# A change to a kernel

A Trainium2 kernel in raw Bass. Each change is traced through the code before it is run; then its result is given, and at the end why.

## The inputs

From the reference program:

~~~python
kernel_name = 'mk_decoder_postln_d2_seqx_r4_7a6aaf'
~~~

The reference program's inputs, by name, type and shape:

~~~text
x: float32 [8, 256, 256]
ctx_1024: float32 [8, 256, 256]
itok_BxSx64_0_2047: int32 [8, 256, 64]
mask_SxS_bc0: bool [256, 256]
L0_attn_w_qkv: float32 [768, 256]
L0_attn_w_o: float32 [256, 256]
L0_xattn_Wq: float32 [256, 256]
L0_xattn_Wk: float32 [256, 256]
L0_xattn_Wv: float32 [256, 256]
L0_xattn_hist_W: float32 [256, 512]
L0_xattn_hist_b: float32 [512]
L0_xattn_hist_ln_g: float32 [512]
L0_xattn_hist_ln_b: float32 [512]
L0_xattn_ctx_W1: float32 [512, 128]
L0_xattn_ctx_b1: float32 [128]
L0_xattn_ctx_W2: float32 [128, 1]
L0_xattn_ctx_b2: float32 [1]
L0_xattn_kg_W1: float32 [512, 256]
L0_xattn_kg_b1: float32 [256]
L0_xattn_kg_ln_g: float32 [256]
L0_xattn_kg_ln_b: float32 [256]
L0_xattn_kg_W2: float32 [256, 144]
L0_xattn_kg_b2: float32 [144]
L0_xattn_proj_W: float32 [256, 256]
L0_xattn_proj_b: float32 [256]
L0_ffn_norm1_w: float32 [256]
L0_ffn_norm2_w: float32 [256]
L0_ffn_Wq: float32 [256, 256]
L0_ffn_Wdkv: float32 [128, 256]
L0_ffn_Wuk: float32 [256, 128]
L0_ffn_Wuv: float32 [256, 128]
L0_ffn_Wo: float32 [256, 256]
L0_ffn_ln_g: float32 [128]
L0_ffn_ln_b: float32 [128]
L0_ffn_gate_w: float32 [4, 256]
L0_ffn_gate_b: float32 [4]
L0_ffn_W1: float32 [4, 1024, 256]
L0_ffn_b1: float32 [4, 1024]
L0_ffn_W2: float32 [4, 256, 1024]
L0_ffn_b2: float32 [4, 256]
L1_attn_qkv_w: float32 [768, 256]
L1_attn_qkv_b: float32 [768]
L1_attn_w1w: float32 [64, 256]
L1_attn_w2w: float32 [64, 256]
L1_attn_r1w: float32 [64, 256]
L1_attn_r2w: float32 [64, 256]
L1_attn_memv_w: float32 [256, 256]
L1_attn_memv_b: float32 [256]
L1_attn_memg_w: float32 [16, 256]
L1_attn_memg_b: float32 [16]
L1_attn_mem_scale: float32 [16]
L1_attn_iter_mix: float32 []
L1_attn_out_w: float32 [256, 256]
L1_attn_out_b: float32 [256]
L1_attn_decay_logits: float32 [16]
L1_xattn_W_q: float32 [256, 256]
L1_xattn_W_kv_down: float32 [128, 256]
L1_xattn_W_kv_up: float32 [512, 128]
L1_xattn_W_out: float32 [256, 256]
L1_ffn_W_Q: float32 [256, 256]
L1_ffn_W_K: float32 [256, 256]
L1_ffn_W_O: float32 [256, 256]
L1_ffn_W_inv: float32 [256, 256]
L1_ffn_V_fwd: float32 [8, 256, 64]
L1_ffn_W_fwd: float32 [8, 256, 64]
L1_ffn_U_fwd: float32 [8, 256, 64]
L1_ffn_b_fwd: float32 [8, 256]
L1_ffn_V_inv: float32 [8, 256, 64]
L1_ffn_W_inv_exp: float32 [8, 256, 64]
L1_ffn_U_inv: float32 [8, 256, 64]
L1_ffn_b_inv: float32 [8, 256]
L1_ffn_router_w1: float32 [256, 256]
L1_ffn_router_b1: float32 [256]
L1_ffn_router_w2: float32 [8, 256]
L1_ffn_router_b2: float32 [8]
L1_ffn_alpha_bi: float32 []
L1_ffn_expert_bias: float32 [8]
~~~

## The kernel

This version passes the check below. Parts that the changes do not touch are left out, as marked.

~~~python
from contextlib import ExitStack
from dataclasses import dataclass
import numpy as np
import concourse.bass as bass
from concourse import mybir
F32 = mybir.dt.float32
BF16 = mybir.dt.bfloat16
I32 = mybir.dt.int32
ALU = mybir.AluOpType
ACT = mybir.ActivationFunctionType
AX = mybir.AxisListType
P = 128
B, T, D = 8, 256, 256
TT = T // P
# ... lines 15 to 18 left out
NE, HID = 4, 1024
# ... lines 20 to 28 left out
LAY0 = [("wv", 512), ("wo", 512), ("xqkv", KT * 768), ("xproj", 512), ("mq", 512), ("mqs", 512), ("muks", D), ("mdkv", KT * LAT), ("mukv", 512),
        ("mo", 512), ("gate", KT * NE), ("w1w", KT * 64), ("w2w", KT * 64),
# ... lines 31 to 51 left out
class Group:
    batches: tuple
    first_tile: int
    tiles: int
    room: int
def grouped(parts):
    groups, tile = [], 0
    for part in parts:
        n = len(part) * T
        tiles = (n + NE * (P - 1)) // P
        groups.append(Group(tuple(part), tile, tiles, n // P))
        tile += tiles
    return groups
class Steps:
    def __init__(self, eng, own, count=None):
        self.eng, self.own, self.count, self.open = eng, own, {} if count is None else count, {}
    def post(self, ins, sem=None):
# ... lines 69 to 72 left out
        self.open[sem.name] = (sem, n)
        return ins
    def settle(self):
        for sem, n in self.open.values():
            self.eng.wait_ge(sem, n)
        self.open = {}
# ... lines 79 to 137 left out
def decoder(nc, x, ctxT, itok, hist, lay0, lay1, const, negm, feat, gate_d, kern_d, x4_d, q_d, k_d, out):
    with ExitStack() as ctx:
# ... lines 140 to 142 left out
        def S(name):
            if name not in names:
                names[name] = stages[-1].enter_context(nc.semaphore(name))
            return names[name]
# ... lines 147 to 159 left out
        queued = [S("gathered")] + [S(f"scattered{g}") for g in range(3)]
# ... lines 161 to 211 left out
        KC = haloU[:].rearrange("p h s c -> p (h s c)").rearrange("p (k a t) -> p k a t", k=KT, a=3)
# ... lines 213 to 234 left out
        Zg, Yt, YL = [Zb[0], Zb[1], Yb[0]], [Yb[1], held[0]], held[1]
# ... lines 236 to 303 left out
        def tiles(src):
# ... lines 305 to 374 left out
        def weave(main, n_main, aside, n_aside):
            done = 0
            for i in range(n_main):
                next(main)
                while done * n_main < (i + 1) * n_aside:
                    next(aside)
                    done += 1
        def braid(main, n_main, asides):
            done = [0] * len(asides)
            for i in range(n_main):
                if main is not None:
                    next(main)
                for j, (steps, n) in enumerate(asides):
                    while done[j] * n_main < (i + 1) * n:
                        next(steps)
                        done[j] += 1
        def alone(steps, n):
            for _ in range(n):
                next(steps)
        ORDER = [8 * k + 2 * j + e for k in range(KT) for e in range(2) for j in range(4)]
        PAIRS = H // 2
        def score_banks(mode):
            return {"conv": [SM[0], SM[1]], "near": [SM[0], SM[1], SC], "causal": [SM[0], SM[1], SC],
                    "tally": [SM[0], SM[1]], "count": [SM[0], SM[1]]}[mode]
        def causal_like(mode):
            return mode in ("causal", "tally", "near")
        def flip_lag(mode):
            return 1 if mode in ("near", "causal", "tally") else 2
# ... lines 403 to 406 left out
        def attention_pe(pe, mode, inst, nth, hs, KFd, between=None):
# ... lines 408 to 430 left out
            def scores(i):
# ... lines 432 to 434 left out
                if mode == "near" and i in (0, PAIRS // 2):
                    pe.wait_ge(S("kc_ready"), nth * 15 + (6 if i == 0 else 15))
                taps = range(3) if mode == "near" else (1,)
                for t in range(TT):
                    cols = P if half and t == 0 else T
                    o = region(mode, t) * T
                    for a in taps:
                        for s, h in pair:
                            keys = KC[strip(h), h // 8, a, 0:cols] if mode == "near" else KFd[strip(h), h // 8, 0:cols]
                            pe.matmul(banks[s % NB][:, o:o + cols], query(h, t, a), keys,
# ... lines 445 to 586 left out
                    act.activation(hs.queries[:, e, k, 1:T + 1], src[:, k, 1:T + 1], ACT.Copy,
                                   scale=factors[:, e:e + 1]).then_inc(hs.asked, 1)
        def attention_dve(dve, st, mode, inst, nth, hs, counts=None, between=None):
            base = inst * H
            banks = score_banks(mode)
            NB = len(banks)
            def mask_scores(s):
                if s >= 2:
                    dve.wait_ge(S("scores_ready"), base + s - 1)
                dve.wait_ge(S("raw_ready"), s + 1)
                st.post(dve.tensor_tensor(AM[s % 2][:, :, 1:T + 1], two(SC), notmask[:], ALU.mult), S("masked"))
            def near_diagonals(s):
                dve.wait_ge(S("scores_ready"), base + s + 1)
                dve.wait_ge(S("diag_ready"), nth * H + s + 1)
                blk = banks[s % NB][:, P - 1:3 * P]
                st.post(dve.tensor_tensor(blk, blk, diagonal(s), ALU.add), S("diag_used"))
                st.settle()
            def row_max(s):
                dve.wait_ge(S("scores_ready"), base + s + 1)
                st.post(dve.tensor_reduce(negmax[:, ORDER[s], :], two(banks[s % NB]), AX.X, ALU.max, negate=True), S("max_ready"))
            def weight(s):
                h = ORDER[s]
                n = base + s
                dve.wait_ge(S("exp_done"), n + 1)
                for t in range(TT):
                    st.post(dve.scalar_tensor_tensor(PR[n % 4][:, t, :], PR[n % 4][:, t, :], 1.0, counts[:, t, :],
                                                     ALU.mult, ALU.mult, accum_out=rsum[:, t, h:h + 1]), S("weighted"))
            lag = 1 if mode == "conv" else 0
            for i in range(attention_slots(mode)):
                for s in (2 * i, 2 * i + 1):
                    if mode == "conv" and s < H:
                        mask_scores(s)
                    if mode == "near" and s < H:
                        near_diagonals(s)
                    if lag <= s < H + lag:
                        row_max(s - lag)
                if mode == "count" and 1 <= i <= PAIRS:
                    weight(2 * i - 2)
                    weight(2 * i - 1)
                if between is not None:
                    between(i)
                if i == attention_slots(mode) - 1:
                    dve.wait_ge(S("exp_done"), base + H)
                    st.settle()
                    st.post(dve.reciprocal(hs.rinv[:], rsum[:]), S("rinv_ready"))
                yield
        def scale_dve(dve, st, ring, inst):
            bank = ring.take(dve)
            ring.release(st, dve.tensor_copy(rT[:], bank[0:H, 0:T]))
            yield
            bank = ring.take(dve)
            dve.wait_ge(oa_free, inst + 1)
            ring.release(st, dve.tensor_tensor(YT[:], two(bank), YT[:], ALU.mult))
            yield
        def idle(n):
            for _ in range(n):
                yield
        def clear_block(queued=()):
            sems = [s for s in names.values() if s not in queued]
            with nc.Block() as block:
                @block.sync
                def _(sp):
                    for s in sems[0::5]:
                        sp.sem_clear(s)
                @block.scalar
                def _(act):
                    for s in sems[1::5]:
                        act.sem_clear(s)
                @block.vector
                def _(dve):
                    for s in sems[2::5]:
                        dve.sem_clear(s)
                @block.gpsimd
                def _(pool):
                    for s in queued:
                        pool.dma_reset(range(s.num, s.num + 1))
                        pool.sem_clear(s)
                    for s in sems[3::5]:
                        pool.sem_clear(s)
                @block.tensor
# ... lines 667 to 673 stand in the diff
        HX = [PRS[:, n * 512:(n + 1) * 512].rearrange("p (k t) -> p k t", k=KT) for n in range(B)]
        EH = [big[:, i * 512:(i + 1) * 512] for i in range(4)]
        EHT = [big[:, 2048 + i * 1024:3072 + i * 1024].rearrange("p (k t) -> p k t", k=4) for i in range(2)]
        EG = [arena[:, RES + n * 1024:RES + (n + 1) * 1024].rearrange("p (t f) -> p t f", t=TT) for n in range(B)]
        A1 = [Y[:, i, :] for i in range(2)]
        GROUPS = ((0, 5), (5, 8))
        AWR = [Z[0:g1 - g0, i, :] for i, (g0, g1) in enumerate(GROUPS)]
        AWS = [small[0:g1 - g0, 8 + 4 * i:12 + 4 * i] for i, (g0, g1) in enumerate(GROUPS)]
        AWC = [XT[:, 0, 128 * i:128 * i + TT * (g1 - g0) ** 2].rearrange("p (t n) -> p t n", t=TT) for i, (g0, g1) in enumerate(GROUPS)]
        CCR = [(X if i else ZT)[0:g1 - g0].rearrange("p k t -> p (k t)") for i, (g0, g1) in enumerate(GROUPS)]
        LG = [SC, SM[1]]
        W2P = small[:, 100:116]
        KP = X2[0:B, 0, :]
        KG = X2[0:B, 1, :]
        KPT = YT[:, 0, 0:2 * B].rearrange("p (k b) -> p k b", k=2)
        K2 = YT[0:B, 1, 0:144]
        K2v = K2.rearrange("b (h n) -> b h n", n=9)
        KH = YT[0:H, 0, 64:64 + 72].rearrange("h (b n) -> h b n", b=B)
        PICK = Xin[0:B].rearrange("b t d -> b (t d)")
        PICK2 = CT[0:B].rearrange("b t d -> b (t d)")
        def pick(b):
            src = PICK if b < 4 else PICK2
            return src[:, b % 4 * P:(b % 4 + 1) * P]
        open_stage()
        with nc.Block() as block:
            hx = Ring([PJ[0], PJ[1], SM[0]], [S(f"hx_full{i}") for i in range(3)], [S(f"hx_free{i}") for i in range(3)])
            ht = Ring(PT, [S(f"ht_full{i}") for i in range(2)], [S(f"ht_free{i}") for i in range(2)])
            a1 = Ring([OA], [S("a1_full")], [S("a1_free")])
            ring = Ring(PJ, pj_full, pj_free)
            @block.sync
            def _(sp):
                w = HIST_AT["ctx_W1"][0]
                sp.dma_start(arena[:, HIST0:HIST0 + w], hist[:, 0:w]).then_inc(S("hist_w_in"), 16)
                sp.dma_start(HX[0], ctxT[0]).then_inc(S("ctx_in0"), 16)
                sp.dma_start(arena[:, HIST0 + w:HIST0 + HIST_N], hist[:, w:HIST_N]).then_inc(S("hist_in"), 16)
                sp.dma_start(HX[1], ctxT[1]).then_inc(S("ctx_in1"), 16)
                sp.dma_start(const_sb[:], const).then_inc(S("const_in"), 16)
                for n in range(2, B):
                    sp.dma_start(HX[n], ctxT[n]).then_inc(S(f"ctx_in{n}"), 16)
                sp.dma_start(mask_in, negm).then_inc(S("mask_in"), 16)
                sp.dma_start(arena[:, 0:RES], lay0[:, 0:RES]).then_inc(S("lay0_in"), 16)
                sp.wait_ge(S("zeroed"), 1)
                for rows_d in rows_of:
                    n = rows_d.shape[0] // P
                    sp.dma_start(rows_d.rearrange("(r p) d -> p r d", p=P), zeros.unsqueeze(1).broadcast_to([P, n, D])).then_inc(S("rows_clear"), 16)
                sp.wait_ge(S("mask_in"), 16)
                sp.wait_ge(S("lay0_in"), 16)
                sp.wait_ge(S("rows_clear"), 16 * len(rows_of))
                sp.wait_ge(S("flag_ready"), 1)
            @block.tensor
            def _(pe):
                W = k3(hist_w("hist_W"), KT)
                def project(n, t):
                    if t == 0:
                        pe.wait_ge(S(f"ctx_in{n}"), 16)
                    bank = hx.claim(pe)
                    for k in range(KT):
                        ins = pe.matmul(bank[:], HX[n][:, k, t * P:(t + 1) * P], W[:, k, :], start=k == 0, stop=k == 1)
                    hx.fill(ins)
                def turn(n):
                    pe.wait_ge(S("gelu_done"), TT * (n + 1))
                    for c2 in range(2):
                        bank = ht.claim(pe)
                        for cc in range(2):
                            for t in range(TT):
                                f = (2 * c2 + cc) * P
                                ins = pe.transpose(bank[:, cc * T + t * P:cc * T + (t + 1) * P], EG[n][:, t, f:f + P], ident)
                        ht.fill(ins)
                def hidden(n):
                    ht.moved(pe)
                    bank = a1.claim(pe)
                    for k in range(4):
                        ins = pe.matmul(bank[:, 0:T], k3(hist_w("ctx_W1"), 4)[:, k, :], EHT[n % 2][:, k, :],
                                        start=k == 0, stop=k == 3)
                    a1.fill(ins)
                def logit(n):
                    i = 0 if n < GROUPS[0][1] else 1
                    g0, g1 = GROUPS[i]
                    pe.wait_ge(S("a1_free"), n + 1)
                    if n == 0:
# ... lines 754 to 757 left out
                for n in range(B + 3):
                    if 0 <= n - 2 < B:
# ... lines 760 to 762 left out
                        turn(n - 2)
# ... lines 764 to 959 left out
            def _(act):
# ... lines 961 to 990 left out
                for j, bank in enumerate((SM[0], SM[1], SC)):
# ... lines 992 to 1011 left out
        def turn(pe, bank, src):
# ... lines 1013 to 1023 left out
        def open_pe(pe, i, bp):
# ... lines 1025 to 1046 left out
            bp.fill(turn(pe, bp.claim(pe), Xs[i % 2]), "act")
# ... lines 1048 to 1084 left out
        def keys_pe(pe, mode, i, bp):
# ... lines 1086 to 1091 left out
            if mode == "near":
# ... lines 1093 to 1102 left out
        def keys_act(act, sa, mode, i, b, bp):
# ... lines 1104 to 1112 left out
            if mode == "near":
# ... lines 1114 to 1117 left out
        def keys_dve(dve, st, mode, i, b, bp):
# ... lines 1119 to 1138 left out
            if mode == "near":
                dve.wait_ge(NEAR.asked, 4 * i + 1)
                for j, (i0, i1) in enumerate(((0, 1), (0, 2), (1, 2))):
                    st.post(dve.tensor_tensor(NP[j], QF[:, :, i0:i0 + T], KF[:, :, i1:i1 + T], ALU.mult), S("products"))
            yield
            if mode == "near":
# ... lines 1145 to 1152 left out
            if mode == "near":
# ... lines 1154 to 1158 left out
            if mode == "near":
# ... lines 1160 to 1167 left out
            if mode == "near":
# ... lines 1169 to 1184 left out
        def near_pool(pool, ps, mode, i):
# ... lines 1186 to 1215 left out
            for slot in range(attention_slots(mode)):
                for s in (2 * slot, 2 * slot + 1):
                    if s < H:
                        diagonal_rows(s) if mode == "near" else band_rows(s)
# ... lines 1220 to 1243 left out
        def join_pe(pe, i, inst, bm):
# ... lines 1245 to 1251 left out
            bm.fill(turn(pe, bm.claim(pe), XM), "dve")
            yield
        def join_dve(dve, st, i, inst, bm):
# ... lines 1255 to 1258 left out
            yield from layernorm_rmsnorm(dve, st, norm_m, token_tiles(X2s[i % 2]), token_tiles(XM), tiles(bank), w0("norm1"), 2 * i + 1, i + 1)
# ... lines 1260 to 1273 left out
        def turn_pe(pe, i, bm):
            bm.fill(row_block(pe, bm.claim(pe), XTm, k3(w0("mdkv"), 2), 0, LAT), "dve")
            yield
            for w in ("mq", "mqs"):
                bm.fill(columns(pe, bm.claim(pe), k3(w0(w), 2), XTm), "dve")
                yield
            pe.wait_ge(S("lat_ready"), 2 * (i + 1))
            bank = bm.claim(pe)
            for t in range(TT):
                ins = pe.transpose(bank[:, t * P:(t + 1) * P], lat[:, t, :], ident)
            bm.fill(ins, "act")
            yield
            for w in (w0("mukv")[:, 0:D], w0("muks")):
                bank = bm.claim(pe)
                for m in range(2):
                    ins = pe.matmul(bank[:, m * T:(m + 1) * T], w[:, m * P:(m + 1) * P], LT, start=True, stop=True)
                bm.fill(ins, "dve")
                yield
            bank = bm.claim(pe)
            for t in range(TT):
                ins = pe.matmul(bank[:, t * D:(t + 1) * D], LT[:, t * P:(t + 1) * P], w0("mukv")[:, D:2 * D],
                                start=True, stop=True)
            bm.fill(ins, "act")
            yield
        def turn_act(act, sm, i, bm):
            yield from idle(3)
            bank = bm.take(act, "act")
            bm.release(sm, act.activation(LT, bank[:, 0:T], ACT.Copy), "act")
            act.wait_ge(S("q_rotated"), i + 1)
            mask_queries(act, QFc, FINE, parq)
            yield
            yield from idle(2)
            if i == 0:
                act.wait_ge(S("values_clear"), 1)
            move_v_act_b(act, sm, bm, VSc)
            yield
        def turn_dve(dve, st, i, bm):
            bank = bm.take(dve, "dve")
            bm.release(st, dve.tensor_copy(lat, two(bank, LAT)), "dve")
            st.settle()
            variance(dve, st, norm_m, token_tiles(lat))
            yield
            def times(w, to):
                bank = bm.take(dve, "dve")
                bm.release(st, dve.tensor_tensor(to, two(bank), w.unsqueeze(1).broadcast_to([P, KT, T]), ALU.mult), "dve")
                st.settle()
            def total(dst):
                return dve.tensor_tensor(dst[:, :, 1:T + 1], dst[:, :, 1:T + 1], Y[:], ALU.add)
            times(w0("cos"), QFc[:, :, 1:T + 1])
            normalized(dve, st, norm_m, token_tiles(lat), token_tiles(lat), 2 * i + 2)
            st.settle()
            for t in range(TT):
                st.post(dve.tensor_tensor(lat[:, t, :], lat[:, t, :], w0("ln_g"), ALU.mult))
            st.settle()
            yield
            times(w0("sin"), Y[:])
            st.post(total(QFc), S("q_rotated"))
            for t in range(TT):
                st.post(dve.tensor_tensor(lat[:, t, :], lat[:, t, :], w0("ln_b"), ALU.add), S("lat_ready"))
            st.settle()
            yield
            yield
            times(w0("cos"), KFc[:, :, 1:T + 1])
            yield
            times(w0("sin"), Y[:])
            st.post(total(KFc), S("k_rotated"))
            st.settle()
            yield
            yield
        def turn_pool(pool, i):
            yield
            root_pool(pool, norm_m, 2 * i + 2)
            yield from idle(TURN - 1)
        def judge_pe(pe, i, inst, bp):
            yield from scaled_out_pe(pe, inst, FINE, bp)
            bank = bp.claim(pe)
            bp.fill(summed(pe, bank, X2s[i % 2], YTc, k3(w0("mo"), 2)), "dve")
            yield
            yield
        def judge_dve(dve, st, q, g, i, inst, bp):
# ... lines 1354 to 1360 stand in the diff
            for t in range(TT):
                st.post(dve.tensor_tensor(Yt[i % 2][:, t, :], bank[:, t * D:(t + 1) * D], X2s[i % 2][:, t, :], ALU.add), S("y_ready"))
            st.settle()
            bp.release(st, dve.memset(small[:, 6:7], 0.0), "dve")
            yield
        def judge_pool(pool, i):
            yield from idle(3)
            root_pool(pool, norm_e, i + 1)
            yield
        def judge_sp(sp, i, b):
            yield from idle(3)
            sp.wait_ge(S("y_ready"), 2 * (i + 1))
            sp.dma_start(x4_d[b].rearrange("o p t d -> (o p) t d"), Yt[i % 2][:]).then_inc(S(f"y_out{i % 2}"), 16)
            yield
        def fine_pe(pe, i, inst):
            pe.wait_ge(S("k_rotated"), i + 1)
            yield from attention_pe(pe, "causal", inst, i, FINE, KFc[:, :, 1:T + 1])
        def move_v_act_b(act, sa, bank_of, dst):
            bank = bank_of.take(act, "act")
            for t in range(TT):
                ins = act.activation(vs_diag(dst, t), head_cols(bank[:, t * D:(t + 1) * D]), ACT.Copy)
                bank_of.release(sa, ins, "act") if t == TT - 1 else sa.post(ins)
        def gate_pe(pe, i, bg):
            pe.wait_ge(S("zn_ready"), 2 * (i + 1))
            bg.fill(turn(pe, bg.claim(pe), Zg[i % len(Zg)]), "act")
            yield
            bank = bg.claim(pe)
            for t in range(TT):
                for k in range(KT):
                    ins = pe.matmul(bank[:, t * NE:(t + 1) * NE], ZT[:, k, t * P:(t + 1) * P],
                                    k3(w0("gate"), 2)[:, k, :], start=k == 0, stop=k == 1)
            bg.fill(ins, "dve")
            yield
            pe.wait_ge(S("onehot_ready"), i + 1)
            bank = bg.claim(pe)
            pe.matmul(bank[:, 0:2 * NE], k3(c("causal"), TT)[:, 0, 0:P], flat(onehot), start=True, stop=False,
                      skip_group_check=True)
            pe.matmul(bank[:, NE:2 * NE], ones[:, 0:P], onehot[:, 0, :], start=False, stop=True, skip_group_check=True)
            pe.matmul(bank[:, 2 * NE:3 * NE], ones[:, 0:P], onehot[:, 0, :], start=True, stop=False, skip_group_check=True)
            bg.fill(pe.matmul(bank[:, 2 * NE:3 * NE], ones[:, 0:P], onehot[:, 1, :], start=False, stop=True,
                              skip_group_check=True), "dve")
            yield
        def gate_act(act, sm, i, bg):
            bank = bg.take(act, "act")
            bg.release(sm, act.activation(ZT[:], two(bank), ACT.Copy), "act")
            yield
            yield
            yield
        first = gate_s[:, 0:NE]
        base = gate_s[:, NE:2 * NE]
        lg = gate_s[:, 8:16].rearrange("p (t e) -> p t e", t=TT)
        top = gate_s[:, 16:18]
        place = gate_s[:, 18:20]
        spot = gate_s[:, 24:32].rearrange("p (t e) -> p t e", t=TT)
        def gate_dve(dve, st, q, i, bg):
            yield
            bank = bg.take(dve, "dve")
            bg.release(st, dve.tensor_tensor(lg, two(bank, NE), w0("gate_b").unsqueeze(1).broadcast_to([P, TT, NE]),
                                             ALU.add), "dve")
            if i == q.batches[0]:
                st.post(dve.tensor_scalar(first, c("iota")[:, 0:NE], float(q.room * P), None, ALU.mult))
                st.post(dve.tensor_scalar(base, c("iota")[:, 0:NE], float(q.room * P), None, ALU.mult))
            st.settle()
            st.post(dve.tensor_reduce(top, lg, AX.X, ALU.max))
            st.settle()
            st.post(dve.tensor_tensor(onehot, lg, top.unsqueeze(2).broadcast_to([P, TT, NE]), ALU.is_equal))
            st.settle()
            st.post(dve.tensor_scalar(left[:, :, 1], onehot[:, :, 0], -1.0, 1.0, ALU.mult, ALU.add))
            st.settle()
            for e in range(1, NE):
                st.post(dve.tensor_tensor(onehot[:, :, e], onehot[:, :, e], left[:, :, e], ALU.mult),
                        S("onehot_ready") if e == NE - 1 else None)
                st.settle()
                if e < NE - 1:
                    st.post(dve.tensor_tensor(left[:, :, e + 1], left[:, :, e], onehot[:, :, e], ALU.subtract))
                    st.settle()
            yield
            bank = bg.take(dve, "dve")
            st.post(dve.tensor_tensor(spot, two(bank, NE), base.unsqueeze(1).broadcast_to([P, TT, NE]), ALU.add))
            st.settle()
# ... lines 1441 to 1448 left out
        def gate_pool(pool, g, i):
# ... lines 1450 to 1452 left out
            for t in range(TT):
                pool.indirect_dma_start(rows_of[g][:, :], bass.IndirectOffsetOnAxis(ap=slots_i[:, i, t:t + 1], axis=0),
                                        Zg[i % len(Zg)][:, t, :], None).then_inc(S(f"scattered{g}"), 16)
            yield
        def route_dve(dve, st, g, q):
            one = slice(0, 1)
            J, K = q.tiles, q.room
# ... lines 1460 to 1493 left out
        def loaded(sp, g, q, a, j):
            return nc.values_load(ids_i[0:1, g, a, j:j + 1], engines=[mybir.EngineType.SP], min_val=0, max_val=3 if a == 0 else 3 * q.room + q.tiles - 1,
                                  skip_runtime_bounds_check_because="counts of comparisons, bounded by their number")
# ... lines 1497 to 1522 left out
        def route_sp(sp, g, q):
            sp.wait_ge(S("routed"), g + 1)
            sp.wait_ge(S(f"scattered{g}"), 16 * TT * len(q.batches))
# ... lines 1526 to 1529 left out
        def tile_sp(sp, g, q, j):
# ... lines 1531 to 1533 left out
            if j + 2 < q.tiles:
                load_up(sp, g, q, j + 2)
            yield
            if j + 2 < q.tiles:
# ... lines 1538 to 1587 left out
        def tile_dve(dve, st, g, q, j, bg):
# ... lines 1589 to 1595 left out
            elif g:
                last = GROUPED[g - 1]
# ... lines 1598 to 1601 left out
        def finish_pe(pe, i, bg):
# ... lines 1603 to 1605 left out
            bg.fill(turn(pe, bg.claim(pe), OUT), "act")
# ... lines 1607 to 1653 left out
        def finish_pool(pool, g, q, i):
            if i == q.batches[0]:
                for p in range(2):
                    pool.wait_ge(S(f"ys_out{g}_{(q.first_tile + p) % 2}"), 16 * ((q.tiles + 1 - p) // 2))
            if i:
                pool.wait_ge(S("added"), i)
            for t in range(TT):
                pool.indirect_dma_start(GY[:, t, :], None, rows_of[g][:, :],
                                        bass.IndirectOffsetOnAxis(ap=slots_i[:, i, t:t + 1], axis=0)).then_inc(S("gathered"), 16)
            yield
            root_pool(pool, norm_b, i + 1)
            yield
            yield
            yield
            yield
        def finish_sp(sp, q, i, out_of):
            def fetch(k):
                sp.wait_ge(S(f"y_out{k % 2}"), 16 * (k // 2 + 1))
                sp.dma_start(YL[:], x4_d[out_of(k)].rearrange("o p t d -> (o p) t d")).then_inc(S("y_back"), 16)
            b = out_of(i)
            if i == q.batches[0]:
                if i:
                    sp.wait_ge(S("out_ready"), 2 * i)
                fetch(i)
            yield
            yield
            sp.wait_ge(S("out_ready"), 2 * (i + 1))
            sp.dma_start(x4_d[b].rearrange("o p t d -> (o p) t d"), OUT[:]).then_inc(S("x_out"), 16)
            if i + 1 in q.batches:
                fetch(i + 1)
            yield
            yield
            sp.wait_ge(S("fs_ready"), i + 1)
            for m in range(4):
                sp.dma_start(feat[b, m].rearrange("o q t -> (o q) t"),
                             FS[64 * (m % 2):64 * (m % 2) + 64, m // 2, :]).then_inc(S("feat_out"), 16)
            sp.wait_ge(S("gs_ready"), i + 1)
            sp.dma_start(gate_d[b].rearrange("o h t -> (o h) t"), GS[:]).then_inc(S("feat_out"), 16)
            yield
        def layer0_programs(block, mode, x_of, out_of, b_of):
            groups = GROUPED if mode == "near" else ALONE
            batches = B if mode == "near" else 1
            spots = {}
            for name, bank in (("p", PT[1]), ("m", PJ[0]), ("g", PJ[1])):
                spots[name] = (bank, {to: S(f"{name}_full_{to}") for to in ("act", "dve")},
                               {to: S(f"{name}_free_{to}") for to in ("act", "dve")})
            def group_of(i):
                return next(g for g, q in enumerate(groups) if i in q.batches)
            def near_inst(i):
                return 2 * i - 1 if i else 0
            def fine_inst(i):
                return 2 * i + 2 if i < batches - 1 else 2 * batches - 1
            SIZE = {"open": OPEN, "keys": KEYS, "join": JOIN, "turn": TURN, "judge": JUDGE, "gate": GATE,
                    "route": ROUTE, "finish": FINISH}
            def slots(plan):
                return sum(TILE * len(range(*what[2:5])) if what[0] == "tiles" else SIZE.get(what[0], what[1]) for what in plan)
            def schedule(attend, do):
                def steps(plan):
                    for what in plan:
                        yield from do(*what)
                def beside(*plans):
                    return [(steps(plan), slots(plan)) for plan in plans if plan]
                if mode == "conv":
                    for plan in ((("open", 0), ("keys", 0)),):
                        alone(steps(plan), slots(plan))
                    alone(attend(mode, 0, 0), attention_slots(mode))
                    plan = (("join", 0), ("turn", 0))
                    alone(steps(plan), slots(plan))
                    alone(attend("causal", 0, 1), attention_slots("causal"))
                    plan = (("judge", 0), ("gate", 0), ("route", 0), ("tiles", 0, 0, groups[0].tiles), ("finish", 0))
                    alone(steps(plan), slots(plan))
                    return
                def near(i, *plans):
                    braid(attend("near", i, near_inst(i)), attention_slots("near"), beside(*plans))
                def fine(i, *plans):
                    braid(attend("causal", i, fine_inst(i)), attention_slots("causal"), beside(*plans))
                def chains(*plans):
                    braid(None, max(slots(plan) for plan in plans), beside(*plans))
                chains((("open", 0), ("keys", 0)))
                near(0, (("open", 1),))
                chains((("keys", 1),), (("join", 0),))
                near(1, (("turn", 0),), (("open", 2),))
                fine(0, (("keys", 2),), (("join", 1),))
                near(2, (("turn", 1),), (("judge", 0), ("open", 3)))
                fine(1, (("keys", 3),), (("join", 2),), (("gate", 0),))
# ... lines 1739 to 1758 stand in the diff
                def attend(kind, i, inst):
                    yield from idle(attention_slots(kind))
                def do(what, n, *span):
                    if what == "open":
                        yield from open_sp(sp, n, x_of(n + 1) if n + 1 < batches else None)
                    elif what == "judge":
                        yield from judge_sp(sp, n, out_of(n))
                    elif what == "route":
                        yield from route_sp(sp, n, groups[n])
                    elif what == "tiles":
                        for j in range(*span[0:3]):
                            yield from tile_sp(sp, n, groups[n], j)
                    elif what == "finish":
                        yield from finish_sp(sp, groups[group_of(n)], n, out_of)
                    else:
                        yield from idle(SIZE.get(what, n))
                schedule(attend, do)
                sp.wait_ge(S("x_in"), 16 * batches)
                sp.wait_ge(S("feat_out"), 80 * batches)
                sp.wait_ge(S("x_out"), 16 * batches)
            @block.tensor
            def _(pe):
                bp, bm, bg = (Bank(*spots[name]) for name in ("p", "m", "g"))
                banks = {"p": bp, "m": bm, "g": bg}
                def attend(kind, i, inst):
                    if kind == "causal":
                        yield from fine_pe(pe, i, inst)
                    else:
                        yield from attention_pe(pe, kind, inst, i, NEAR, KF[:, :, 1:T + 1])
                def do(what, n, *span):
                    if what == "open":
                        yield from open_pe(pe, n, bp)
                    elif what == "keys":
                        yield from keys_pe(pe, mode, n, bp)
                    elif what == "join":
                        yield from join_pe(pe, n, near_inst(n), bm)
                    elif what == "turn":
                        yield from turn_pe(pe, n, bm)
                    elif what == "judge":
                        yield from judge_pe(pe, n, fine_inst(n), bp)
                    elif what == "gate":
                        yield from gate_pe(pe, n, banks[span[0]] if span else bg)
                    elif what == "tiles":
                        for j in range(*span[0:3]):
                            yield from tile_pe(pe, groups[n], j, banks[span[3]] if len(span) == 4 else bg)
                    elif what == "finish":
                        yield from finish_pe(pe, n, banks[span[0]] if span else bg)
                    else:
                        yield from idle(SIZE.get(what, n))
                schedule(attend, do)
            @block.vector
            def _(dve):
                bp, bm, bg = (Bank(*spots[name]) for name in ("p", "m", "g"))
                posted = {}
                sta, stp, stm, stg = (Steps(dve, S(f"dve_{name}"), posted) for name in ("a", "p", "m", "g"))
                banks, steps = {"p": bp, "m": bm, "g": bg}, {"p": stp, "m": stm, "g": stg}
                def attend(kind, i, inst):
                    yield from attention_dve(dve, sta, kind, inst, i, FINE if kind == "causal" else NEAR)
                def do(what, n, *span):
                    if what == "open":
                        yield from open_dve(dve, stp, n, bp)
                    elif what == "keys":
                        yield from keys_dve(dve, stp, mode, n, b_of(n), bp)
                    elif what == "join":
                        yield from join_dve(dve, stm, n, near_inst(n), bm)
                    elif what == "turn":
                        yield from turn_dve(dve, stm, n, bm)
                    elif what == "judge":
                        yield from judge_dve(dve, stp, groups[group_of(n)], group_of(n), n, fine_inst(n), bp)
                    elif what == "gate":
                        yield from gate_dve(dve, steps[span[0]] if span else stg, groups[group_of(n)], n, banks[span[0]] if span else bg)
                    elif what == "route":
                        yield from route_dve(dve, stg, n, groups[n])
                    elif what == "tiles":
                        for j in range(*span[0:3]):
                            bank, st = (banks[span[3]], steps[span[3]]) if len(span) == 4 else (bg, stg)
                            yield from tile_dve(dve, st, n, groups[n], j, bank)
                    elif what == "finish":
                        yield from finish_dve(dve, steps[span[0]] if span else stg, n, banks[span[0]] if span else bg)
                    else:
# ... lines 1839 to 1841 left out
            def _(pool):
# ... lines 1843 to 1849 left out
                def do(what, n, *span):
                    if what == "open":
                        yield from open_pool(pool, n)
                    elif what == "keys":
                        yield from keys_pool(pool, ps, mode, n, b_of(n))
                    elif what == "join":
                        yield from join_pool(pool, n)
                    elif what == "turn":
                        yield from turn_pool(pool, n)
                    elif what == "judge":
                        yield from judge_pool(pool, n)
                    elif what == "gate":
                        yield from gate_pool(pool, group_of(n), n)
                    elif what == "finish":
                        yield from finish_pool(pool, group_of(n), groups[group_of(n)], n)
                    elif what == "tiles":
# ... lines 1866 to 1870 left out
            def _(act):
# ... lines 1872 to 1877 left out
                def do(what, n, *span):
                    if what == "open":
                        yield from open_act(act, sp_, n, bp)
                    elif what == "keys":
                        yield from keys_act(act, sp_, mode, n, b_of(n), bp)
                    elif what == "turn":
                        yield from turn_act(act, sm, n, bm)
                    elif what == "gate":
                        yield from gate_act(act, steps[span[0]] if span else sg, n, banks[span[0]] if span else bg)
                    elif what == "tiles":
# ... lines 1888 to 1890 left out
                    elif what == "finish":
                        yield from finish_act(act, steps[span[0]] if span else sg, n, banks[span[0]] if span else bg)
                    elif what == "join":
# ... lines 1894 to 1899 left out
        with nc.If(differs == 0):
            with nc.Block() as block:
                layer0_programs(block, "near", lambda i: x[i], lambda i: slice(i + 1, i + 2), lambda i: i)
# ... lines 1903 to 1912 left out
        with nc.Block() as block:
# ... lines 1914 to 2147 left out
            def fold_act(act):
                for u, (_, both, (_, act_part)) in enumerate(folds):
# ... lines 2150 to 2210 left out
        def start_pe(pe, i, ba):
            pe.wait_ge(S(f"x_in{i % 2}"), 16 * (i // 2 + 1))
            ba.fill(turn(pe, ba.claim(pe), X1s[i % 2]), "act")
# ... lines 2214 to 2265 left out
        def middle_pe(pe, i, bj):
# ... lines 2267 to 2271 left out
            bj.fill(turn(pe, bj.claim(pe), X2r[i % 2]), "dve")
            yield
        def middle_dve(dve, st, i, bj):
            yield from scaled_out_dve(dve, st, tally_inst(i), TALLY, bj)
            bank = bj.take(dve, "dve")
            layernorm(dve, st, norm_a, token_tiles(X2r[i % 2]), tiles(bank), i + 1, S("x2_ready"))
# ... lines 2278 to 2340 left out
        def end_dve(dve, st, i, ba):
            yield from scaled_out_dve(dve, st, count_inst(i), COUNT, ba)
            bank = ba.take(dve, "dve")
            layernorm(dve, st, norm_e, token_tiles(Zb[i % 2]), tiles(bank), i + 1, S("z_ready"))
# ... lines 2345 to 2389 left out
        def feed_pe(pe, i, ba, bf):
            pe.wait_ge(S("z_ready"), TT * (i + 1))
            bf.fill(turn(pe, bf.claim(pe), Zb[i % 2]), "dve")
# ... lines 2393 to 2441 left out
        def feed_act(act, sm, i, ba, bf):
            yield
            for br, bank_of in enumerate((ba, bf)):
# ... lines 2445 to 2531 left out
        def layer1_schedule(attend, thread):
            begun = {}
            def steps(plan):
                for what, i, n in plan:
                    if (what, i) not in begun:
                        begun[what, i] = thread(what, i)
                    for _ in range(n):
                        next(begun[what, i])
# ... lines 2540 to 2542 left out
            def chains(*plans):
                braid(None, max(sum(n for _, _, n in plan) for plan in plans), beside(plans))
# ... lines 2545 to 2554 left out
            chains(opened(0))
            tally(0, (("hot", 0, HOT_FIRST + HOT_REST),))
            chains((("middle", 0, JOIN),), opened(1))
# ... lines 2558 to 2560 left out
            chains((("ask", B - 1, TURN),), fed(B - 3), ended(B - 2))
            count(B - 1, fed(B - 2))
            chains(fed(B - 2), ended(B - 1))
            chains((("feed", B - 1, 2 * FEED_PART),))
# ... lines 2565 to 2647 left out
def kernel(**inputs):
# ... lines 2649 to 2681 left out
    W.update({"wv": chunks(a["L0_attn_w_qkv"][512:].T), "wo": chunks(a["L0_attn_w_o"].T),
# ... lines 2683 to 2687 left out
              "gate": chunks(a[q + "gate_w"].T), "W1": chunks(a[q + "W1"].reshape(4096, 256).T),
# ... lines 2689 to 2764 left out
~~~

## The check

Each version is built for the chip and then run in the instruction-level simulator with its race detector on. The run must end, and the outputs must be finite and agree with the reference within bounds. A version can fail by a data race, a semaphore race, a deadlock, NaN or inf, wrong values, a read of memory that it has not written, or a refusal by the build. The simulator fills memory that was never written with NaN and refuses most reads of bytes that still belong to an earlier tile. The race detector takes semaphore waits and drains, with what follows from them, as order. Queue order serves between TensorE's matmuls and transposes, except in the row-tile case below; on another engine it does not order a compute instruction's write after an earlier compute instruction's read, whatever the distance. It also counts as data races, when nothing orders them, two engines on one PSUM bank and 32-partition quadrant, reads included; two matmuls from different row tiles of one tiling mode into one bank and quadrant; and two Pool instructions in which different Q7 cores both read or both write the same 16 partitions, the cores being counted from each operand's start partition. A wait on an engine's compute instruction covers its earlier compute instructions. Most reads of SBUF or PSUM bytes last written under another tensor's name are refused, padding included.

## Change 1, to the kernel above

~~~diff
--- before.py
+++ after.py
@@ -667,7 +667,7 @@
                 def _(pe):
                     for s in sems[4::5]:
                         pe.sem_clear(s)
-        GROUPED = grouped(((0, 1, 2), (3, 4, 5), (6, 7)))
+        GROUPED = grouped(((0, 1, 2, 3), (4, 5, 6), (7,)))
         ALONE = grouped(((0,),))
         rows_of = [nc.dram_tensor(f"rows{g}", ((3 * q.room + q.tiles) * P, D), F32, kind="Internal").ap() for g, q in enumerate(GROUPED)]
         zeros = OT[:, 0, 0:D]
@@ -1354,7 +1354,9 @@
             yield from scaled_out_dve(dve, st, inst, FINE, bp)
             bank = bp.take(dve, "dve")
             if i >= len(Zg):
-                dve.wait_ge(S(f"scattered{g - 1}"), 16 * TT * (i - q.batches[0] + 1))
+                earlier = i - len(Zg)
+                of = next(n for n, group in enumerate(GROUPED) if earlier in group.batches)
+                dve.wait_ge(S(f"scattered{of}"), 16 * TT * len([n for n in GROUPED[of].batches if n < i]))
             if i >= 2:
                 dve.wait_ge(S(f"y_out{i % 2}"), 16 * (i // 2))
             yield from rmsnorm(dve, st, norm_e, token_tiles(Zg[i % len(Zg)]), tiles(bank), w0("norm2"), i + 1, S("zn_ready"))
@@ -1739,20 +1741,20 @@
                 near(3, (("turn", 2),), (("judge", 1), ("open", 4)))
                 fine(2, (("keys", 4),), (("join", 3),), (("gate", 1),))
                 near(4, (("turn", 3),), (("judge", 2), ("open", 5)))
-                fine(3, (("keys", 5),), (("join", 4),), (("gate", 2), ("route", 0), ("rest", 3)))
-                near(5, (("turn", 4),), (("judge", 3), ("open", 6)), (("tiles", 0, 0, 3),))
-                fine(4, (("keys", 6),), (("join", 5),), (("gate", 3), ("tiles", 0, 3, 5)))
-                near(6, (("turn", 5),), (("judge", 4), ("open", 7)), (("tiles", 0, 5, 8),))
-                fine(5, (("keys", 7),), (("join", 6),), (("gate", 4), ("tiles", 0, 8, 9), ("finish", 0)))
-                near(7, (("turn", 6),), (("judge", 5),), (("finish", 1), ("finish", 2)))
-                fine(6, (("join", 7),), (("gate", 5), ("route", 1), ("rest", 4), ("tiles", 1, 0, 1)))
-                chains((("turn", 7),), (("judge", 6), ("gate", 6, "p")), (("tiles", 1, 1, 3),))
-                fine(7, (("tiles", 1, 3, 7, 2, "g"),), (("tiles", 1, 4, 7, 2, "m"),))
-                chains((("judge", 7), ("gate", 7, "p")), (("tiles", 1, 7, 9, 2, "g"),), (("tiles", 1, 8, 9, 2, "m"),))
-                chains((("route", 2),))
-                chains((("finish", 3, "p"), ("finish", 4, "p"), ("finish", 5, "p")), (("tiles", 2, 0, 7, 2, "g"),),
-                       (("tiles", 2, 1, 7, 2, "m"),))
-                chains((("finish", 6, "p"), ("finish", 7, "p")))
+                fine(3, (("keys", 5),), (("join", 4),), (("gate", 2),))
+                near(5, (("turn", 4),), (("judge", 3), ("open", 6)))
+                fine(4, (("keys", 6),), (("join", 5),), (("gate", 3), ("route", 0), ("rest", 3)))
+                near(6, (("turn", 5),), (("judge", 4), ("open", 7)), (("tiles", 0, 0, 3),))
+                fine(5, (("keys", 7),), (("join", 6),), (("gate", 4), ("tiles", 0, 3, 5)))
+                near(7, (("turn", 6),), (("judge", 5),), (("tiles", 0, 5, 8),))
+                fine(6, (("join", 7),), (("gate", 5), ("tiles", 0, 8, 10)))
+                chains((("turn", 7),), (("judge", 6), ("gate", 6, "p"), ("route", 1)), (("tiles", 0, 10, 11), ("finish", 0)))
+                fine(7, (("tiles", 1, 0, 7, 2, "g"),), (("tiles", 1, 1, 7, 2, "m"),), (("finish", 1, "p"), ("finish", 2, "p")))
+                chains((("judge", 7), ("gate", 7, "p"), ("route", 2)), (("tiles", 1, 8, 9, 2, "g"),),
+                       (("tiles", 1, 7, 9, 2, "m"), ("finish", 3, "m")))
+                chains((("finish", 4, "p"), ("finish", 5, "p"), ("finish", 6, "p")), (("tiles", 2, 0, 5, 2, "g"),),
+                       (("tiles", 2, 1, 5, 2, "m"),))
+                chains((("finish", 7, "p"),))
             @block.sync
             def _(sp):
                 sp.dma_start(Xin[:], x_of(0)).then_inc(S("x_in"), 16)
~~~

### Trace

1. The diff, hunk by hunk.
 - `GROUPED` goes from (0,1,2),(3,4,5),(6,7) to (0..3),(4,5,6),(7). It touches `rows_of`, the index ranges in `loaded`, and the counts on `scattered{g}` and `ys_out{g}_{p}`.
 - `judge_dve` gets a new `scattered` wait guarding `Zg[i % 3]`.
 - The plan from `fine(3)` on moves routes, tiles and finishes, the last two among spots p, m and g (banks `PT[1]`, `PJ[0]`, `PJ[1]`).

2. Group sizes. `tiles = (n + NE * (P - 1)) // P`. Group 0: n=1024, 1532//128 = 11 tiles, room 8, first 0. Group 1: n=768, 1276//128 = 9 tiles, room 6, first 11. Group 2: n=256, 764//128 = 5 tiles, room 2, first 20. The total is 25, as with 9+9+7. First tiles were 0, 9, 18, so the parities even, odd, even are kept.
 `rows_of` has 35, 27 and 11 blocks of 128 rows. The highest slot in group 0 is 3*1024+1023 = 4095, below 4480. The `loaded` limit is 3*8+11-1 = 34, the last block. The conv path uses `ALONE` (5 tiles, room 2) and `rows_of[0]`, which only grew. `rows_clear` takes its row counts from the shapes. These close.

3. Do `ids_i` and the routing scratch hold J=11 and K=8? The largest before were 9 and 6. The allocations and the body of `route_dve` (lines 1460 to 1493) are left out. This stays open as a possible refusal or out-of-bounds access; no printed line shows one.

4. The new wait in `judge_dve`. Does it cover the old reader of `Zg[i % 3]`, and can it be met?
 - i=3: earlier 0, of=0, batches below 3 are 0,1,2: 16*2*3 = 96. Gate 2 is in `fine(3)`, judge 3 in `near(5)`, so the scatters exist.
 - i=4: earlier 1, of=0, count 128; gate 3 is in `fine(4)`, judge 4 in `near(6)`.
 - i=5 and i=6: of=0, count 128, already issued.
 - i=7: earlier 4, of=1, batches 4,5,6, count 96; gate 6 is in the chain before.
 Can different increments meet the count? For i=3 a further scatter of group 0 would need gate 3, whose `pe.wait_ge(S("zn_ready"), 8)` needs this judge. So 96 is every increment that can exist then. For the others the count is the group's total. The DMA page of the Trainium skill warns that increments of DMAs in flight together can fill each other's count; waiting for the whole sum escapes that. No semaphore race and no unreachable value here.

5. `first` and `base` are reset when `i == q.batches[0]`, that is in gates 0, 4 and 7. Route 0 must precede gate 4: it follows gate 3 in `fine(4)`, and gate 4 is in `fine(5)`. Route 1 follows gate 6 in its plan, and gate 7 is a chain later. Route 2 follows gate 7. The order holds. Gate 6 posts on `stp` and route 1 on `stg`; settling one `Steps` does not wait for the other. Whether gate's tail settles lies in lines 1441 to 1448, left out. Gate 7 then route 2 has the same pairing in the passing plan, with nothing but the plan boundary between, so the new pairing adds no new edge of that kind.

6. All tiles and finishes present once? Group 0: 0-2, 3-4, 5-7, 8-9, 10: eleven. Group 1: g takes 0,2,4,6, m takes 1,3,5, then g 8 and m 7: nine. Group 2: g 0,2,4 and m 1,3: five. Finishes: 0; 1,2; 3; 4,5,6; 7. Complete and in rising order.

7. The chain with turn 7, judge 6 + gate 6 + route 1, and tile 10 + finish 0. Could SP hold itself? `route_sp` begins with `sp.wait_ge(S("routed"), 2)` and a wait for `scattered1` at 96. Route 1 is at the end of its plan; tile 10 heads the other, and `braid` gives every engine the same order. `finish_pool(0)` waits `ys_out0_0` at 16*6 and `ys_out0_1` at 16*5: six even and five odd tiles, all ahead in the plan. One danger remains: if `route_dve` signals `routed` in a late slot while SP already waits in an early one, finish 0's `fetch` could sit behind it. The slot count ROUTE and the yields are left out; `fetch(0)` sits at finish's first step, ahead of the route's end. No printed cycle.

8. `fine(7)` beside tiles on g and m and finishes 1, 2 on p. The banks `PJ[1]`, `PJ[0]`, `PT[1]` differ from each other and from `SM[0]`, `SM[1]`, `SC` of the causal scores. Keys are finished, so no other plan claims p. On SP, `finish_sp(1)` fetches 2 after `out_ready` at 4; `y_out0` at 32 was reached by judge 2. No conflict.

9. Next chain: tile 8 is listed on g before tile 7 on m. Is a reversed order a fault? With FINISH 5 from the printed yields, and TILE taken as 4 and ROUTE as 1 (both left out), n_main is 9. Tile 8 steps at i=0, 2, 4, 6; tile 7 at i=0, 1, 2, 3. Only the first step is reversed, 8 ahead of 7. Their `load_up` calls come from tiles 6 and 5, and tile 5 starts first in `fine(7)` (2/3 against 3/4), but both calls fall at i=8, where g is braided ahead of m, so loads go 8, then 7. Stores count per parity: tile 8 is absolute 19, tile 7 is 18. A counter over all tiles inside lines 1538 to 1587 could object, but none is printed. Both halves keep their parity stream: g even j, m odd j.

10. Same chain: route 2 loads group 2 tiles 0 and 1 (absolute 20, 21) at i=7, after tiles 18 and 19 have stepped through. Finish 3 on m follows tile 7 on m. `finish_sp(3)` skips the fetch since 4 is not in group 0; `finish_sp(4)` waits `out_ready` at 8, then `y_out0` at 48, met by judges 0, 2, 4. `YL` is thus read before it is rewritten.

11. The last chains. `finish_pool(4)`: first 11, so p=0 waits `ys_out1_1` at 16*5 and p=1 `ys_out1_0` at 16*4; tiles 0,2,4,6,8 and 1,3,5,7 agree. `finish_pool(7)`: first 20, `ys_out2_0` at 48 and `ys_out2_1` at 32; tiles 0,2,4 and 1,3 agree. SP's final totals on `feat_out` and `x_out` depend only on B.

12. Weighing. No printed line yields a certain fault. The riskiest new access is the rewrite of `Zg[i % 3]` across uneven groups; the `scattered{of}` wait with counts 96 or 128 closes it. Residual risks rank as: capacity of the index tables for 11 tiles, scratch shared between a route and a finish in one chain, and the 8-before-7 start. The forecast is a pass, with moderate confidence.

Verdict before the run: it passes the check (chance of passing: 66 in 100).

### Result

The version passed the check. It also gave the right result on a Trainium2 chip.

## Why change 1 passed

A near version failed with a semaphore race:

~~~text
SemaphoreRace: DVE (I-9498) waits for semaphore $102 scattered0 >= 32, which can be met by Pool (I-11311) (incremented it to 16), Pool (I-11314) (incremented it to 32) and also by Pool (I-11571) (incremented it to 80), Pool (I-11574) (incremented it to 96): on hardware the wait may pass after either.
~~~

From that version to this one:

~~~diff
--- before.py
+++ after.py
@@ -1357,5 +1357,5 @@
                 earlier = i - len(Zg)
                 of = next(n for n, group in enumerate(GROUPED) if earlier in group.batches)
-                dve.wait_ge(S(f"scattered{of}"), 16 * TT * (earlier - GROUPED[of].batches[0] + 1))
+                dve.wait_ge(S(f"scattered{of}"), 16 * TT * len([n for n in GROUPED[of].batches if n < i]))
             if i >= 2:
                 dve.wait_ge(S(f"y_out{i % 2}"), 16 * (i // 2))
~~~

The exposed place is the reuse of `Zg[i % len(Zg)]` in `judge_dve`, while Pool's scatters still read its old contents. For i=3 the slot belonged to batch 0, so `earlier` is 0 and `of` is 0.

The near version waited for `16 * TT * (earlier - GROUPED[of].batches[0] + 1)` = 32, batch 0's share alone. Batches 0, 1 and 2 all raise `scattered0`, to 96 in total, and gate 2 is planned before judge 3. The message shows it: `scattered0 >= 32` can be met by the increments to 16 and 32, and also by those to 80 and 96, which by count are batch 2's. The DMA page states the rule: DMAs in flight together on one semaphore can fill each other's count, so a partial total does not show that the earlier one landed.

The passing line counts every batch of the group below i: 96 for i=3, 128 for i=4, 5 and 6, and 96 on `scattered1` for i=7. Each is all the increments possible by then; batch 3's scatters need judge 3 itself.

The kernel before the change also waited for 32 at i=3. There `("route", 0)`, whose `route_sp` waits for 96, stood ahead of judge 3; that this ordered the scatters for DVE is likely, its deciding lines being left out.

The trace in hindsight. The forecast was right. Step 4 decided it: it asked whether different increments could meet the count and closed that with "every increment that can exist then", 96 for i=3, through `zn_ready` at 8. The near version's message bears out that reasoning. Steps 3, 5, 7, 9 and 10 rested partly on left-out lines: the index table capacity, the tail of `gate_dve`, the bodies of `route_dve` and `route_sp`, and the values of TILE and ROUTE. The pass settles for the simulator, and the correct chip run supports, that 11 tiles fit, that route 1 beside finish 0 does not hang, and that starting tile 8 before tile 7 is harmless.

To carry over. When regrouping batches whose DMAs share a semaphore, check that each buffer-reuse wait asks for the sum of all increments possible at that point, save those ordered after the increments it counts, and not merely the share of the one DMA it guards, unless other waits already order the engine after that DMA and after enough increments to meet the count. A wait on a smaller count may have relied on an ordering step that the new plan moves later.
